# A change to a kernel

A Trainium2 kernel in Tile for eight cores. Each change is traced through the code before it is run; then its result is given, and at the end why.

## The inputs

From the reference program:

~~~python
kernel_name = 'mk_xattn_seq_d1_seqx_r4_04629a'
~~~

The reference program's inputs, by name, type and shape, before any split over the cores:

~~~text
x: bfloat16 [4, 1024, 256]
ctx_1024: bfloat16 [4, 77, 256]
L0_xattn_sa_ln_g: bfloat16 [256]
L0_xattn_sa_ln_b: bfloat16 [256]
L0_xattn_sa_in_w: bfloat16 [768, 256]
L0_xattn_sa_in_b: bfloat16 [768]
L0_xattn_sa_out_w: bfloat16 [256, 256]
L0_xattn_sa_out_b: bfloat16 [256]
L0_xattn_ca_q_ln_g: bfloat16 [256]
L0_xattn_ca_q_ln_b: bfloat16 [256]
L0_xattn_ca_kv_ln_g: bfloat16 [256]
L0_xattn_ca_kv_ln_b: bfloat16 [256]
L0_xattn_ca_in_w: bfloat16 [768, 256]
L0_xattn_ca_in_b: bfloat16 [768]
L0_xattn_ca_out_w: bfloat16 [256, 256]
L0_xattn_ca_out_b: bfloat16 [256]
L0_xattn_moe_ln_g: bfloat16 [256]
L0_xattn_moe_ln_b: bfloat16 [256]
L0_xattn_router_w: bfloat16 [8, 256]
L0_xattn_router_b: bfloat16 [8]
L0_xattn_e_fc1_w: bfloat16 [8, 1024, 256]
L0_xattn_e_fc1_b: bfloat16 [8, 1024]
L0_xattn_e_fc2_w: bfloat16 [8, 256, 1024]
L0_xattn_e_fc2_b: bfloat16 [8, 256]
~~~

## The kernel

This version passes the check below.

~~~python
import concourse.bass as bass
import concourse.tile as tile
from concourse import mybir
from concourse.masks import make_identity
BF = mybir.dt.bfloat16
F32 = mybir.dt.float32
U32 = mybir.dt.uint32
I32 = mybir.dt.int32
F16 = mybir.dt.float16
ACT = mybir.ActivationFunctionType
ALU = mybir.AluOpType
AX = mybir.AxisListType
P = 128
D = 256
S = 1024
OWN = 512
H = 16
NE = 8
FF = 1024
KC = 77
BLK = 64
NBLK = 24
NPAIR = NBLK // 2
SLOTS = BLK * NBLK
PRE = "L0_xattn_"
def input_shard_spec():
    b = ("core_a", "core_b")
    return {"x": (b, None, None), "ctx_1024": (b, None, None)}
def kernel(tc, ins, outs):
    nc = tc.nc
    w = {k[len(PRE):]: v for k, v in ins.items() if k.startswith(PRE)}
    with (
        tc.sbuf_pool(name="const", bufs=1) as cp,
        tc.sbuf_pool(name="work", bufs=2) as wp,
        tc.psum_pool(name="psum", bufs=1) as pp,
    ):
        Kernel(nc, tc, ins, w, outs[0], cp, wp, pp).run()
class SaUnit:
    def __init__(self, k, t, hq, kc):
        self.k, self.t, self.hq, self.kc = k, t, hq, kc
    def scores(self):
        k, kc = self.k, self.kc
        self.sc = k.big()
        for b in range(2):
            k.nc.tensor.matmul(self.sc[:, b, :].rearrange("p (h q) -> p h q", h=4), k.kT[:, self.hq, kc * P:(kc + 1) * P],
                               k.qM[:, self.hq, 4 * b:4 * b + 4, self.t * P:(self.t + 1) * P], start=True, stop=True)
    def exp(self):
        self.ex = self.k.wp.tile([P, 2, 512], BF, name="ex", tag="ex", bufs=4)
        self.k.nc.scalar.activation(self.ex[:], self.sc[:], ACT.Exp, scale=0.25)
    def av(self):
        k, kc, hq = self.k, self.kc, self.hq
        e = self.ex[:].rearrange("p a b -> p (a b)")
        if kc == 0:
            k.sa_acc = k.acc((P, 8, 32))
            k.nc.tensor.matmul(k.sa_acc[:].rearrange("p a b -> p (a b)"), k.zero[0:1, 0:P], k.zero[0:1, 0:256], start=True, stop=False)
        for h in range(8):
            k.nc.tensor.matmul(k.sa_acc[:, h, 0:17], e[:, h * P:(h + 1) * P], k.V[:, kc, hq * 8 + h, :], start=False, stop=kc == 7 and h == 7)
        if kc == 7:
            k.normalize(0, self.t, hq, k.sa_acc, k.a_tok)
            if hq == 1:
                k.side.append(k.chain(self.t))
class CaUnit:
    def __init__(self, k, t, hq, q2T):
        self.k, self.t, self.hq, self.q2T, self.done = k, t, hq, q2T, False
    def scores(self):
        k = self.k
        self.sc = k.big()
        f = self.sc[:].rearrange("p a b -> p (a b)")
        for h in range(8):
            k.nc.tensor.matmul(f[:KC, h * P:(h + 1) * P], k.k2M[:, self.hq, h, :], self.q2T[:, self.hq, :], start=True, stop=True)
    def exp(self):
        self.ex = self.k.wp.tile([P, 2, 512], BF, name="ex", tag="ex", bufs=4)
        self.k.nc.scalar.activation(self.ex[:KC], self.sc[:KC], ACT.Exp, scale=0.25)
    def av(self):
        k = self.k
        acc = k.misc((P, 8, 32))
        e = self.ex[:].rearrange("p a b -> p (a b)")
        for h in range(8):
            k.nc.tensor.matmul(acc[:, h, 0:17], e[:KC, h * P:(h + 1) * P], k.V2[:KC, self.hq * 8 + h, :], start=True, stop=True)
        k.normalize(1, self.t, self.hq, acc, k.a2_tok)
        self.done = True
class Kernel:
    def __init__(self, nc, tc, ins, w, out, cp, wp, pp):
        self.nc, self.tc, self.ins, self.w, self.out = nc, tc, ins, w, out
        self.cp, self.wp, self.pp = cp, wp, pp
        self.halves = pp.tile([P, 2, 256], F32, name="halves")
        self.turn = 0
    def big(self, shape=(P, 2, 512), dt=F32):
        return self.pp.tile(list(shape), dt, name="big", tag="big", bufs=3)
    def acc(self, shape=(P, 512), dt=F32):
        return self.pp.tile(list(shape), dt, name="acc", tag="acc", bufs=1)
    def misc(self, shape=(P, 256), dt=F32):
        self.turn = 1 - self.turn
        a = self.halves[:, self.turn, :]
        n = 1
        for d in shape[1:]:
            n *= d
        if dt != F32:
            a = a.bitcast(dt)
        a = a[0:shape[0], 0:n]
        if len(shape) == 3:
            a = a.rearrange("p (a b) -> p a b", a=shape[1])
        return a
    def const(self, shape, dt, name):
        return self.cp.tile(list(shape), dt, name=name)
    def run(self):
        self.load()
        E = mybir.EngineType
        with self.tc.manual_schedule(engines={E.PE, E.Activation, E.DVE, E.Pool}):
            self.start()
            self.attention()
            self.moe()
            self.gather()
    def load(self):
        nc, w = self.nc, self.w
        const = self.const
        x, ctx = self.ins["x"], self.ins["ctx_1024"]
        early = self.early = const([P, 3, 2048], BF, "early")
        self.xs = early[:, 0, :].rearrange("p (t d) -> p t d", t=8)
        self.vecE = const([3, D], BF, "vecE")
        self.vecL = const([7, D], BF, "vecL")
        self.wT = {nm: const([P, 2, 3 * D], BF, f"{nm}_wT") for nm in ("sa", "ca")}
        self.woT = {nm: const([P, 2, D], BF, f"{nm}_woT") for nm in ("sa", "ca")}
        self.bc = {}
        for nm in ("sa", "ca"):
            self.bc[nm, "v"] = const([P, D], BF, f"{nm}_vb")
            self.bc[nm, "o"] = const([P, D], BF, f"{nm}_ob")
        self.rb = const([P, NE], BF, "rb")
        self.rw = const([NE, D], BF, "rw")
        self.b1 = const([NE, FF], BF, "b1")
        self.b2 = const([NE, D], BF, "b2")
        self.cx = const([P, D], BF, "cx")
        self.w1T = const([P, NE, 2, FF], BF, "w1T")
        self.w2T = const([P, NE, 8, D], BF, "w2T")
        for i, k in enumerate(("sa_ln_g", "sa_ln_b")):
            nc.scalar.dma_start(out=self.vecE[i:i + 1, :], in_=w[k][:].unsqueeze(0))
        nc.scalar.dma_start(out=self.vecE[2:3, :], in_=w["sa_in_b"][0:256].unsqueeze(0))
        nc.scalar.preload_act_table_set("natural_log_exp_and_others")
        dma = nc.sync.dma_start
        for hf in range(2):
            dma(out=self.xs[:, hf * 4:(hf + 1) * 4, :], in_=x[0, hf * 512:(hf + 1) * 512, :].rearrange("(t p) d -> p t d", p=P))
        nc.sync.dma_start_transpose(self.wT["sa"][:], w["sa_in_w"][:, :])
        dma(out=self.bc["sa", "v"][:], in_=w["sa_in_b"][512:768].partition_broadcast(P))
        dma(out=self.cx[:KC, :], in_=ctx[0, :, :])
        for i, k in enumerate(("ca_q_ln_g", "ca_q_ln_b", "ca_kv_ln_g", "ca_kv_ln_b", "moe_ln_g", "moe_ln_b")):
            dma(out=self.vecL[i:i + 1, :], in_=w[k][:].unsqueeze(0))
        dma(out=self.vecL[6:7, :], in_=w["ca_in_b"][0:256].unsqueeze(0))
        nc.sync.dma_start_transpose(self.wT["ca"][:], w["ca_in_w"][:, :])
        dma(out=self.bc["ca", "v"][:], in_=w["ca_in_b"][512:768].partition_broadcast(P))
        dma(out=self.bc["sa", "o"][:], in_=w["sa_out_b"][:].partition_broadcast(P))
        dma(out=self.bc["ca", "o"][:], in_=w["ca_out_b"][:].partition_broadcast(P))
        nc.sync.dma_start_transpose(self.woT["sa"][:], w["sa_out_w"][:, :])
        nc.sync.dma_start_transpose(self.woT["ca"][:], w["ca_out_w"][:, :])
        dma(out=self.rb[:], in_=w["router_b"][:].partition_broadcast(P))
        dma(out=self.rw[:], in_=w["router_w"][:, :])
        dma(out=self.b1[:], in_=w["e_fc1_b"][:, :])
        dma(out=self.b2[:], in_=w["e_fc2_b"][:, :])
        for e in range(NE):
            nc.sync.dma_start_transpose(self.w1T[:, e], w["e_fc1_w"][e, :, :])
            nc.sync.dma_start_transpose(self.w2T[:, e], w["e_fc2_w"][e, :, :])
    def start(self):
        nc, const = self.nc, self.const
        pid = nc.partition_id()
        self.half = half = pid % 2
        self.ident = const([P, P], BF, "ident")
        make_identity(nc, self.ident[:])
        self.eps = const([P, 1], F32, "eps")
        nc.gpsimd.memset(self.eps[:], 1e-5)
        self.mask = const([P, 8], F32, "mask")
        nc.gpsimd.memset(self.mask[:], 1.0)
        nc.gpsimd.affine_select(out=self.mask[:], in_=self.mask[:], pattern=[[-16, 8]], compare_op=ALU.is_ge, fill=0.0, base=0, channel_multiplier=1)
        nc.gpsimd.affine_select(out=self.mask[:], in_=self.mask[:], pattern=[[16, 8]], compare_op=ALU.is_ge, fill=0.0, base=15, channel_multiplier=-1)
        self.V = const([P, 8, H, 17], BF, "V")
        nc.gpsimd.memset(self.V[:, :, :, 16:17], 1.0)
        self.iota8 = const([P, NE], F32, "iota8")
        nc.gpsimd.iota(self.iota8[:], [[1, NE]], base=0, channel_multiplier=0, allow_small_or_imprecise_dtypes=True)
        self.iotaS = const([P, SLOTS], F16, "iotaS")
        nc.gpsimd.iota(self.iotaS[:], [[1, SLOTS]], base=0, channel_multiplier=0, allow_small_or_imprecise_dtypes=True)
        self.ones = const([P, P], BF, "ones")
        nc.gpsimd.memset(self.ones[:], 1.0)
        self.upper = const([P, P], BF, "upper")
        nc.gpsimd.affine_select(out=self.upper[:], in_=self.ones[:], pattern=[[1, P]], compare_op=ALU.is_ge, fill=0.0, base=-1, channel_multiplier=-1)
        self.prefix = const([NE, 2, NE], BF, "prefix")
        nc.gpsimd.memset(self.prefix[:], float(BLK))
        nc.gpsimd.affine_select(out=self.prefix[:, 0, :], in_=self.prefix[:, 0, :], pattern=[[1, NE]], compare_op=ALU.is_ge, fill=0.0, base=-1, channel_multiplier=-1)
        nc.gpsimd.affine_select(out=self.prefix[:, 1, :], in_=self.prefix[:, 1, :], pattern=[[1, NE]], compare_op=ALU.is_ge, fill=0.0, base=0, channel_multiplier=-1)
        self.iotaB = const([NE, NBLK], F32, "iotaB")
        nc.gpsimd.iota(self.iotaB[:], [[BLK, NBLK]], base=0, channel_multiplier=0, allow_small_or_imprecise_dtypes=True)
        self.iotaP = const([P, NPAIR], F32, "iotaP")
        nc.gpsimd.iota(self.iotaP[:], [[P, NPAIR]], base=0, channel_multiplier=1, allow_small_or_imprecise_dtypes=True)
        self.V2 = const([P, H, 17], BF, "V2")
        nc.gpsimd.memset(self.V2[:, :, 16:17], 1.0)
        self.zero = const([P, 512], BF, "zero")
        nc.vector.memset(self.zero[:], 0.0)
        xh = self.early[:, 1, :].rearrange("p (t d) -> p t d", t=8)
        nst = const([P, 8, 2], F32, "nst")
        mv = const([P, 8, 2], F32, "mv0")
        rs = const([P, 8], F32, "rs0")
        junk = const([P, D], F32, "junk")
        hT = self.hT = self.early[:, 2, :].rearrange("p (c s) -> p c s", c=2)
        lnE = self.lnE = const([P, 2, 3], F32, "lnE")
        self.kT = const([P, 2, S], BF, "kT")
        self.qc = const([P, 2, OWN], BF, "qc")
        self.qM = const([P, 2, 8, OWN], BF, "qM")
        warm = self.big()
        for i in range(10):
            nc.tensor.matmul(warm[:, i % 2, :], self.zero[:, 0:P], self.zero[:], start=True, stop=True)
        def act_stats(t):
            nc.scalar.activation(junk[:], self.xs[:, t, :], ACT.Identity, scale=-1.0 / D, accum_out=nst[:, t, 0:1])
            nc.scalar.activation(junk[:], self.xs[:, t, :], ACT.Square, bias=nst[:, t, 0:1], accum_out=nst[:, t, 1:2])
        def xhat(t):
            if t < 6:
                nc.vector.tensor_scalar(xh[:, t, :], self.xs[:, t, :], mv[:, t, 0:1], rs[:, t:t + 1], ALU.subtract, ALU.mult)
            else:
                nc.vector.tensor_scalar(xh[:, t, :], self.xs[:, t, :], nst[:, t, 0:1], rs[:, t:t + 1], ALU.add, ALU.mult)
        def tr_half(hf):
            ps = self.big((P, 2, 512), BF)
            for t in range(4):
                for dc in range(2):
                    nc.tensor.transpose(ps[:, dc, t * P:(t + 1) * P], xh[:, hf * 4 + t, dc * P:(dc + 1) * P], self.ident[:])
            return ps
        def evac_half(hf, ps):
            dst = hT[:, :, hf * 512:(hf + 1) * 512]
            nc.vector.tensor_scalar(dst[:, 0], ps[:, 0, :], lnE[:, 0, 0:1], lnE[:, 0, 1:2], ALU.mult, ALU.add)
            nc.scalar.activation(dst[:, 1], ps[:, 1, :], ACT.Identity, scale=lnE[:, 1, 0:1], bias=lnE[:, 1, 1:2])
        act_stats(6)
        self.stats_many([self.xs[:, t, :] for t in range(4)], [mv[:, t, :] for t in range(4)])
        self.rstd(rs[:, 0:4], mv[:, 0:4, 1])
        act_stats(7)
        ps = self.misc((P, 2, 4), BF)
        for dc in range(2):
            nc.tensor.transpose(ps[:, dc, 0:3], self.vecE[:, dc * P:(dc + 1) * P], self.ident[:3, :3])
        self.stats_many([self.xs[:, t, :] for t in (4, 5)], [mv[:, t, :] for t in (4, 5)])
        self.rstd(rs[:, 4:6], mv[:, 4:6, 1])
        self.rstd(rs[:, 6:8], nst[:, 6:8, 1], scale=1.0 / D)
        for t in range(4):
            xhat(t)
        nc.vector.tensor_copy(lnE[:], ps[:, :, 0:3])
        p0 = tr_half(0)
        xhat(4)
        xhat(5)
        evac_half(0, p0)
        xhat(6)
        xhat(7)
        p1 = tr_half(1)
        evac_half(1, p1)
        k0 = self.k_mm(0, 0, self.big())
        self.q_proj(0, 0, 256)
        k1 = self.k_mm(0, 1, self.big())
        nc.scalar.activation(self.kT[:, 0, 0:512], k0[:, 0, :], ACT.Copy)
        self.q_mask(0, 0, 256, range(0, 6))
        for h in range(6, 8):
            nc.scalar.activation(self.qM[:, 0, h, 0:256], self.qc[:, 0, 0:256], ACT.Copy, scale=self.mask[:, h:h + 1])
        nc.vector.tensor_copy(self.kT[:, 0, 512:1024], k1[:, 0, :])
        self.xbo = const([P, 4, D], F32, "xbo")
        for t in range(4):
            nc.gpsimd.tensor_tensor(self.xbo[:, t, :], self.xs[:, bass.ds(half * 4 + t, 1), :].rearrange("p a d -> p (a d)"), self.bc["sa", "o"][:], ALU.add)
    def stats_many(self, xs, mvs):
        sts = []
        for xa in xs:
            st = self.wp.tile([P, 6], F32, name="st", tag="st", bufs=8)
            self.nc.vector.bn_stats(st[:], xa)
            sts.append(st)
        for st, mv in zip(sts, mvs):
            self.nc.vector.bn_aggr(mv, st[:])
    def stats(self, xa, mv, p=P):
        st = self.wp.tile([P, 6], F32, name="st", tag="st", bufs=8)
        self.nc.vector.bn_stats(st[:p], xa)
        self.nc.vector.bn_aggr(mv, st[:p])
    def rstd(self, r, var, scale=1.0, p=P):
        self.nc.scalar.activation(r, var, ACT.Ln, bias=self.eps[:p, 0:1], scale=scale)
        self.nc.scalar.activation(r, r, ACT.Exp, scale=-0.5)
    def k_mm(self, g, hf, ps):
        for dc in range(2):
            self.nc.tensor.matmul(ps[:, 0, :], self.wT["sa"][:, dc, D + g * P:D + (g + 1) * P], self.hT[:, dc, hf * 512:(hf + 1) * 512], start=dc == 0, stop=dc == 1)
        return ps
    def k_proj(self, g, c0):
        ps = self.misc()
        for dc in range(2):
            self.nc.tensor.matmul(ps[:], self.wT["sa"][:, dc, D + g * P:D + (g + 1) * P], self.hT[:, dc, c0:c0 + 256], start=dc == 0, stop=dc == 1)
        self.nc.vector.tensor_copy(self.kT[:, g, c0:c0 + 256], ps[:])
    def q_proj(self, g, c0, n):
        nc = self.nc
        ps = self.misc()
        for dc in range(2):
            nc.tensor.matmul(ps[:, :n], self.wT["sa"][:, dc, g * P:(g + 1) * P], self.hT[:, dc, bass.ds(self.half * OWN + c0, n)], start=dc == 0, stop=dc == 1)
        nc.vector.tensor_scalar(self.qc[:, g, c0:c0 + n], ps[:, :n], self.lnE[:, g, 2:3], None, ALU.add)
    def q_mask(self, g, c0, n, heads, eng=None):
        for h in heads:
            (eng or self.nc.vector).tensor_scalar(self.qM[:, g, h, c0:c0 + n], self.qc[:, g, c0:c0 + n], self.mask[:, h:h + 1], None, ALU.mult)
    def v_proj(self, kt):
        nc = self.nc
        ps = self.misc()
        for dc in range(2):
            nc.tensor.matmul(ps[:, :D], self.hT[:, dc, kt * P:(kt + 1) * P], self.wT["sa"][:, dc, 2 * D:3 * D], start=dc == 0, stop=dc == 1)
        nc.vector.tensor_tensor(self.V[:, kt, :, 0:16], ps[:, :D].rearrange("p (h r) -> p h r", r=16),
                                self.bc["sa", "v"][:].rearrange("p (h r) -> p h r", r=16), ALU.add)
    def background(self):
        nc, const = self.nc, self.const
        for kt in range(2, 8):
            yield lambda: self.v_proj(kt)
        for c0 in range(0, S, 256):
            yield lambda: self.k_proj(1, c0)
        yield lambda: self.q_proj(1, 0, 256)
        yield lambda: self.q_mask(1, 0, 256, range(4))
        yield lambda: self.q_mask(1, 0, 256, range(4, 8))
        for g in range(2):
            yield lambda: self.q_proj(g, 256, 256)
            for hh in range(4):
                yield lambda: self.q_mask(g, 256, 256, range(2 * hh, 2 * hh + 2))
        self.lnL = const([P, 2, 7], F32, "lnL")
        def vecs():
            ps = self.misc((P, 2, 8), BF)
            for dc in range(2):
                nc.tensor.transpose(ps[:, dc, 0:7], self.vecL[:, dc * P:(dc + 1) * P], self.ident[:7, :7])
            nc.vector.tensor_copy(self.lnL[:], ps[:, :, 0:7])
        yield vecs
        ch = const([P, D], BF, "ch")
        cT = const([P, 2, KC], BF, "cT")
        cmv = const([P, 2], F32, "cmv")
        crs = const([P, 1], F32, "crs")
        yield lambda: self.stats(self.cx[:KC, :], cmv[:KC, :], KC)
        yield None
        yield None
        def ctx_x():
            self.rstd(crs[:KC], cmv[:KC, 1:2], p=KC)
            nc.vector.tensor_scalar(ch[:KC, :], self.cx[:KC, :], cmv[:KC, 0:1], crs[:KC, 0:1], ALU.subtract, ALU.mult)
        yield ctx_x
        def ctx_t():
            ps = self.misc((P, 2, KC + 3), BF)
            for dc in range(2):
                nc.tensor.transpose(ps[:, dc, :KC], ch[:KC, dc * P:(dc + 1) * P], self.ident[:KC, :KC])
            for dc in range(2):
                nc.vector.tensor_scalar(cT[:, dc, :], ps[:, dc, :KC], self.lnL[:, dc, 2:3], self.lnL[:, dc, 3:4], ALU.mult, ALU.add)
        yield ctx_t
        kc2 = const([P, 2, KC], BF, "kc2")
        self.k2M = const([P, 2, 8, KC], BF, "k2M")
        def ctx_k():
            ps = self.misc((P, 2, 128))
            for g in range(2):
                for dc in range(2):
                    nc.tensor.matmul(ps[:, g, :KC], self.wT["ca"][:, dc, D + g * P:D + (g + 1) * P], cT[:, dc, :], start=dc == 0, stop=dc == 1)
            nc.vector.tensor_copy(kc2[:], ps[:, :, :KC])
        yield ctx_k
        def ctx_v():
            ps = self.misc()
            for dc in range(2):
                nc.tensor.matmul(ps[:KC, :D], cT[:, dc, :], self.wT["ca"][:, dc, 2 * D:3 * D], start=dc == 0, stop=dc == 1)
            nc.vector.tensor_tensor(self.V2[:KC, :, 0:16], ps[:KC, :D].rearrange("p (h r) -> p h r", r=16),
                                    self.bc["ca", "v"][:KC, :].rearrange("p (h r) -> p h r", r=16), ALU.add)
        yield ctx_v
        def k2mask(g):
            for h in range(8):
                nc.gpsimd.tensor_scalar(self.k2M[:, g, h, :], kc2[:, g, :], self.mask[:, h:h + 1], None, ALU.mult)
        yield lambda: k2mask(0)
        yield lambda: k2mask(1)
        self.rwT = const([P, 2, NE], BF, "rwT")
        def small():
            ps = self.misc((P, 128), BF)
            for dc in range(2):
                nc.tensor.transpose(ps[:, dc * NE:(dc + 1) * NE], self.rw[:, dc * P:(dc + 1) * P], self.ident[:NE, :NE])
            nc.vector.tensor_copy(self.rwT[:], ps[:, 0:2 * NE].rearrange("p (c e) -> p c e", c=2))
        yield small
    def attention(self):
        nc, const = self.nc, self.const
        for nm, dt in (("x2", F32), ("x2o", F32), ("x3", F32)):
            setattr(self, nm, const([P, 4, D], dt, nm))
        self.h3T = const([P, 2, OWN], BF, "h3T")
        self.a_tok = const([P, 4, H, 16], BF, "a_tok")
        self.a2_tok = const([P, 4, H, 16], BF, "a2_tok")
        self.gate = const([P, 4, NE], BF, "gate")
        self.pick = const([P, 2, 4, NE], F32, "pick")
        self.A = const([P, 4, NE], BF, "A")
        self.rank = const([P, 4, NE], F32, "rank")
        self.xm = const([P, 4, D], BF, "xm")
        self.den = const([P, 2, 4, H], F32, "den")
        self.rcp = const([P, 2, 4, H], F32, "rcp")
        order = ((0, 0), (1, 0), (0, 1), (1, 1), (2, 0), (2, 1), (3, 0), (3, 1))
        self.stream = [SaUnit(self, t, hq, kc) for t, hq in order for kc in range(8)]
        self.stream.reverse()
        self.urgent = []
        self.side = [self.background()]
        self.fifo = []
        for i in range(3):
            self.issue()
            if i < 2:
                self.v_proj(i)
        while self.fifo or self.side:
            if self.fifo:
                u = self.fifo.pop(0)
                u.exp()
                self.issue()
                u.av()
            for g in list(self.side):
                step = next(g, self)
                if step is self:
                    self.side.remove(g)
                elif step is not None:
                    step()
            if not self.fifo:
                self.issue()
    def issue(self):
        if self.urgent:
            u = self.urgent.pop(0)
        elif self.stream:
            u = self.stream.pop()
        else:
            return
        u.scores()
        self.fifo.append(u)
    def normalize(self, which, t, hq, acc, dst):
        nc = self.nc
        den = self.den[:, which, t, hq * 8:hq * 8 + 8]
        rcp = self.rcp[:, which, t, hq * 8:hq * 8 + 8]
        nc.vector.reciprocal(rcp, acc[:, :, 16])
        nc.vector.tensor_tensor(dst[:, t, hq * 8:hq * 8 + 8, :], acc[:, :, 0:16], rcp.unsqueeze(2).broadcast_to([P, 8, 16]), ALU.mult)
        nc.vector.tensor_copy(den, acc[:, :, 16])
    def chain(self, t):
        nc, wp = self.nc, self.wp
        st = {}
        q0 = t * P
        def tr(src):
            ps = self.misc((P, 2, P), BF)
            for dc in range(2):
                nc.tensor.transpose(ps[:, dc, :], src[:, dc * P:(dc + 1) * P], self.ident[:])
            st["ps"] = ps
        def tr_a(src):
            tr(src[:, t].rearrange("p h r -> p (h r)"))
            aT = wp.tile([P, 2, P], BF, name="aT", tag="aT", bufs=2)
            nc.vector.tensor_copy(aT[:], st["ps"][:])
            st["aT"] = aT
        def outp(nm, res, dst):
            ps = self.misc((P, D))
            for dc in range(2):
                nc.tensor.matmul(ps[:], st["aT"][:, dc, :], self.woT[nm][:, dc, :], start=dc == 0, stop=dc == 1)
            nc.vector.tensor_tensor(dst[:, t, :], ps[:], res[:, t, :], ALU.add)
            mv = wp.tile([P, 2], F32, name="mv", tag="mv", bufs=2)
            self.stats(dst[:, t, :], mv[:])
            st["mv"] = mv
        def xhat(src):
            r = wp.tile([P, 1], F32, name="rstd", tag="rstd", bufs=2)
            self.rstd(r[:], st["mv"][:, 1:2])
            xh = self.xm[:, t, :]
            nc.vector.tensor_scalar(xh, src[:, t, :], st["mv"][:, 0:1], r[:], ALU.subtract, ALU.mult)
            st["xh"] = xh
        def tr_h(dst, i):
            tr(st["xh"])
            for dc in range(2):
                nc.vector.tensor_scalar(dst(dc), st["ps"][:, dc, :], self.lnL[:, dc, i:i + 1], self.lnL[:, dc, i + 1:i + 2], ALU.mult, ALU.add)
        yield None
        yield lambda: tr_a(self.a_tok)
        yield lambda: outp("sa", self.xbo, self.x2)
        yield None
        yield None
        yield lambda: xhat(self.x2)
        nc.gpsimd.tensor_tensor(self.x2o[:, t, :], self.x2[:, t, :], self.bc["ca", "o"][:], ALU.add)
        h2T = wp.tile([P, 2, P], BF, name="h2T", tag="h2T", bufs=2)
        yield lambda: tr_h(lambda dc: h2T[:, dc, :], 0)
        q2T = wp.tile([P, 2, P], BF, name="q2T", tag="q2T", bufs=2)
        def q2p():
            ps = self.misc((P, 2, P))
            for g in range(2):
                for dc in range(2):
                    nc.tensor.matmul(ps[:, g, :], self.wT["ca"][:, dc, g * P:(g + 1) * P], h2T[:, dc, :], start=dc == 0, stop=dc == 1)
            for g in range(2):
                nc.vector.tensor_scalar(q2T[:, g, :], ps[:, g, :], self.lnL[:, g, 6:7], None, ALU.add)
        yield q2p
        yield None
        us = [CaUnit(self, t, hq, q2T) for hq in range(2)]
        self.urgent += us
        while not us[1].done:
            yield None
        yield None
        yield lambda: tr_a(self.a2_tok)
        yield lambda: outp("ca", self.x2o, self.x3)
        yield None
        yield None
        yield lambda: xhat(self.x3)
        yield lambda: tr_h(lambda dc: self.h3T[:, dc, q0:q0 + P], 4)
        lg = wp.tile([P, NE], F32, name="lg", tag="lg", bufs=2)
        mx = wp.tile([P, 8], F32, name="mx", tag="mx", bufs=2)
        ix = wp.tile([P, 8], U32, name="ix", tag="ix", bufs=2)
        ixf = wp.tile([P, 2], F32, name="ixf", tag="ixf", bufs=2)
        d = wp.tile([P, 4], F32, name="dd", tag="dd", bufs=2)
        g1 = wp.tile([P, NE], F32, name="g1", tag="g1", bufs=2)
        def logits():
            ps = self.misc()
            for dc in range(2):
                nc.tensor.matmul(ps[:, :NE], self.h3T[:, dc, t * P:(t + 1) * P], self.rwT[:, dc, :], start=dc == 0, stop=dc == 1)
            nc.vector.tensor_tensor(lg[:], ps[:, :NE], self.rb[:], ALU.add)
            nc.vector.max_with_indices(mx[:], ix[:], lg[:])
            nc.vector.tensor_copy(ixf[:], ix[:, 0:2])
            nc.vector.tensor_tensor(d[:, 0:1], mx[:, 1:2], mx[:, 0:1], ALU.subtract)
            for k in range(2):
                nc.vector.tensor_scalar(self.pick[:, k, t, :], self.iota8[:], ixf[:, k:k + 1], None, ALU.is_equal)
            nc.vector.tensor_tensor(self.A[:, t, :], self.pick[:, 0, t, :], self.pick[:, 1, t, :], ALU.add)
        yield logits
        yield None
        yield None
        def gates():
            nc.scalar.activation(d[:, 1:2], d[:, 0:1], ACT.Exp)
            ps = self.misc((P, NE))
            nc.tensor.matmul(ps[:], self.upper[:], self.A[:, t, :], start=True, stop=t == 0)
            for k in range(t):
                nc.tensor.matmul(ps[:], self.ones[:], self.A[:, k, :], start=False, stop=k == t - 1)
            nc.vector.tensor_copy(self.rank[:, t, :], ps[:])
            nc.vector.tensor_scalar(d[:, 2:3], d[:, 1:2], 1.0, None, ALU.add)
            nc.vector.reciprocal(d[:, 2:3], d[:, 2:3])
            nc.vector.tensor_tensor(d[:, 3:4], d[:, 1:2], d[:, 2:3], ALU.mult)
            nc.vector.tensor_scalar(g1[:], self.pick[:, 0, t, :], d[:, 2:3], None, ALU.mult)
            nc.vector.scalar_tensor_tensor(self.gate[:, t, :], self.pick[:, 1, t, :], d[:, 3:4], g1[:], ALU.mult, ALU.add)
        yield gates
    def moe(self):
        nc, const, wp = self.nc, self.const, self.wp
        nc.scalar.preload_act_table_set("gelu_and_others")
        cnt = self.misc((NE, 1))
        for t in range(4):
            nc.tensor.matmul(cnt, self.A[:, t, :], self.ones[:, 0:1], start=t == 0, stop=t == 3)
        cn = const([NE, 1], F32, "cn")
        nc.vector.tensor_copy(cn[:], cnt)
        more = const([NE, NBLK], F32, "more")
        nc.vector.tensor_scalar(more[:], self.iotaB[:], cn[:], None, ALU.is_lt)
        nb = const([NE, 1], F32, "nb")
        nc.vector.tensor_reduce(nb[:], more[:], axis=AX.X, op=ALU.add)
        nbb = const([NE, 1], BF, "nbb")
        nc.vector.tensor_copy(nbb[:], nb[:])
        pre = const([NE, 2, NE], BF, "pre")
        nc.vector.tensor_scalar(pre[:], self.prefix[:], nb[:], None, ALU.mult)
        ps = self.misc((P, 2, NE))
        nc.tensor.matmul(ps.rearrange("p a b -> p (a b)"), self.ones[0:NE, :], pre[:].rearrange("p a b -> p (a b)"), start=True, stop=True)
        ps2 = self.misc((NE, 2))
        for i in range(2):
            nc.tensor.matmul(ps2[:, i:i + 1], self.prefix[:, i, :], nbb[:], start=True, stop=True)
        lim = const([P, 2, NE], F32, "lim")
        nc.vector.tensor_copy(lim[:], ps)
        nc.vector.tensor_tensor(self.rank[:], self.rank[:], lim[:, 0:1, :].broadcast_to([P, 4, NE]), ALU.add)
        sel = const([P, 2, 4, NE], F32, "sel")
        nc.vector.tensor_tensor(sel[:], self.pick[:], self.rank[:].unsqueeze(1).broadcast_to([P, 2, 4, NE]), ALU.mult)
        slot = const([P, 2, 4], F32, "slot")
        nc.vector.tensor_reduce(slot[:], sel[:], axis=AX.X, op=ALU.add)
        disp = self.qM[:].rearrange("p a b c -> p (a b c)")[:, 0:4 * SLOTS].rearrange("p (t s) -> p t s", t=4)
        comb = self.early[:].rearrange("p a b -> p (a b)").rearrange("p (n t k) -> p n t k", n=NPAIR, t=4)
        xd = [const([P, 2, 512], BF, f"xd{g}") for g in range(3)]
        hot = const([NE, SLOTS], BF, "hot")
        tmp = const([NE, 512], BF, "hottmp")
        own = const([NE, 2], F32, "own")
        def dispatch(g):
            cs = slice(g * 512, (g + 1) * 512)
            for t in range(4):
                nc.vector.tensor_scalar(disp[:, t, cs], self.iotaS[:, cs], slot[:, 0, t:t + 1], None, ALU.is_equal)
                nc.vector.scalar_tensor_tensor(disp[:, t, cs], self.iotaS[:, cs], slot[:, 1, t:t + 1], disp[:, t, cs], ALU.is_equal, ALU.add)
                nc.sync.dma_start_transpose(comb[:, 4 * g:4 * g + 4, t, :], disp[:, t, cs])
            ps = self.big()
            for t in range(4):
                for dc in range(2):
                    nc.tensor.matmul(ps[:, dc, :], self.xm[:, t, dc * P:(dc + 1) * P], disp[:, t, cs], start=t == 0, stop=t == 3)
            nc.vector.tensor_scalar(xd[g][:, 0, :], ps[:, 0, :], self.lnL[:, 0, 4:5], self.lnL[:, 0, 5:6], ALU.mult, ALU.add)
            nc.scalar.activation(xd[g][:, 1, :], ps[:, 1, :], ACT.Identity, scale=self.lnL[:, 1, 4:5], bias=self.lnL[:, 1, 5:6])
        dispatch(0)
        nc.vector.tensor_copy(own[:], ps2)
        for g in range(3):
            cs = slice(g * 512, (g + 1) * 512)
            nc.vector.tensor_scalar(tmp[:], self.iotaS[0:NE, cs], own[:, 1:2], None, ALU.is_lt)
            nc.vector.scalar_tensor_tensor(hot[:, cs], self.iotaS[0:NE, cs], own[:, 0:1], tmp[:], ALU.is_ge, ALU.mult)
        past = const([1, NBLK, NE], F32, "past")
        nc.vector.tensor_tensor(past[:], self.iotaB[0:1, :].unsqueeze(2).broadcast_to([1, NBLK, NE]), lim[0:1, 1:2, :].broadcast_to([1, NBLK, NE]), ALU.is_ge)
        be = const([1, NBLK], F32, "be")
        nc.vector.tensor_reduce(be[:], past[:], axis=AX.X, op=ALU.add)
        bei = const([1, NBLK], I32, "bei")
        nc.vector.tensor_scalar(bei[:], be[:], float(NE - 1), None, ALU.min)
        _, ex = nc.values_load_multi_w_load_instructions(bei[0:1, :], engines=(mybir.EngineType.PE,), min_val=0, max_val=NE - 1)
        gps = self.misc((P, NPAIR, NE))
        mine = const([P, NPAIR, NE], F32, "mine")
        under = const([P, NPAIR, NE], F32, "under")
        ip = self.iotaP[:].unsqueeze(2).broadcast_to([P, NPAIR, NE])
        nc.vector.tensor_tensor(mine[:], ip, lim[:, 0:1, :].broadcast_to([P, NPAIR, NE]), ALU.is_ge)
        nc.vector.tensor_tensor(under[:], ip, lim[:, 1:2, :].broadcast_to([P, NPAIR, NE]), ALU.is_lt)
        nc.vector.tensor_tensor(mine[:], mine[:], under[:], ALU.mult)
        gsl = const([P, NPAIR], F32, "gsl")
        y = self.big((P, 2, 2, 256))
        gT = const([NE, OWN], BF, "gT")
        h1 = [const([P, 8, 512], BF, f"h1{g}") for g in range(2)]
        def fc1(g):
            for c2 in range(4):
                pb = self.big()
                for cc in range(2):
                    c = c2 * 2 + cc
                    nc.tensor.matmul(pb[:, cc, :], self.b1[:, c * P:(c + 1) * P], hot[:, g * 512:(g + 1) * 512], start=True, stop=False)
                    for b in range(8):
                        for dc in range(2):
                            nc.tensor.matmul(pb[:, cc, b * BLK:(b + 1) * BLK],
                                             self.w1T[:, bass.ds(ex[g * 8 + b], 1), dc, c * P:(c + 1) * P].rearrange("p a f -> p (a f)"),
                                             xd[g][:, dc, b * BLK:(b + 1) * BLK], start=False, stop=b == 7 and dc == 1)
                nc.scalar.activation(h1[g % 2][:, 2 * c2:2 * c2 + 2, :], pb[:], ACT.Gelu)
        def gates(g):
            for b in range(4 * g, 4 * g + 4):
                for t in range(4):
                    nc.tensor.matmul(gps[:, b, :], disp[:, t, b * P:(b + 1) * P], self.gate[:, t, :], start=t == 0, stop=t == 3)
            cs = slice(4 * g, 4 * g + 4)
            nc.vector.tensor_tensor(under[:, cs, :], gps[:, cs, :], mine[:, cs, :], ALU.mult)
            nc.vector.tensor_reduce(gsl[:, cs], under[:, cs, :], axis=AX.X, op=ALU.add)
        def fc2(g):
            for b in range(4):
                pair = g * 4 + b
                ps = self.acc((P, 2, P))
                for k in range(2):
                    for dc in range(2):
                        for c in range(8):
                            nc.tensor.matmul(ps[:, dc, k * BLK:(k + 1) * BLK],
                                             self.w2T[:, bass.ds(ex[2 * pair + k], 1), c, dc * P:(dc + 1) * P].rearrange("p a f -> p (a f)"),
                                             h1[g % 2][:, c, b * P + k * BLK:b * P + (k + 1) * BLK], start=c == 0, stop=c == 7)
                eT = wp.tile([P, 2, P], BF, name="eT", tag="eT", bufs=2)
                nc.scalar.activation(eT[:], ps[:], ACT.Copy)
                ps = self.misc((P, D), BF)
                for dc in range(2):
                    nc.tensor.transpose(ps[:, dc * P:(dc + 1) * P], eT[:, dc, :], self.ident[:])
                eo = wp.tile([P, D], BF, name="eo", tag="eo", bufs=4)
                nc.vector.tensor_scalar(eo[:], ps, gsl[:, pair:pair + 1], None, ALU.mult)
                for t in range(4):
                    nc.tensor.matmul(y[:, t // 2, t % 2, :], comb[:, pair, t, :], eo[:], start=False, stop=pair == NPAIR - 1 and t % 2 == 1)
        for k in range(2):
            nc.tensor.matmul(y[:, k].rearrange("p a b -> p (a b)"), self.zero[0:1, 0:P], self.zero[0:1, :], start=True, stop=False)
        gates(0)
        fc1(0)
        dispatch(1)
        gates(1)
        ps3 = self.misc((NE, OWN), BF)
        for t in range(4):
            nc.tensor.transpose(ps3[:, t * P:(t + 1) * P], self.gate[:, t, :], self.ident[:])
        nc.vector.tensor_copy(gT[:], ps3)
        for t in range(4):
            nc.tensor.matmul(y[:, t // 2, t % 2, :], gT[:, t * P:(t + 1) * P], self.b2[:], start=False, stop=False)
        fc1(1)
        fc2(0)
        dispatch(2)
        gates(2)
        fc1(2)
        fc2(1)
        fc2(2)
        self.yb = const([P, 4, D], BF, "yb")
        for t in range(4):
            nc.vector.tensor_tensor(self.yb[:, t, :], y[:, t // 2, t % 2, :], self.x3[:, t, :], ALU.add)
    def gather(self):
        nc, tc = self.nc, self.tc
        every = self.w1T[:].rearrange("p e c f -> p e (c f)")[:, :, 0:1024]
        with tc.collective(replica_groups=[list(range(8))], shared_outs=[every], sems=1) as cc:
            (recv,) = cc.sems
            inc = cc.remote_dma_broadcast_einops(every, self.yb[:].rearrange("p t d -> p (t d)"), remote_sem=recv, repeat="R p f -> S p R f")
            cc.wait_inc(recv, inc, acquire=[every])
        for r in range(8):
            nc.sync.dma_start(out=self.out[r // 2, (r % 2) * 512:(r % 2 + 1) * 512, :].rearrange("(t p) d -> p t d", p=P),
                              in_=every[:, r, :].rearrange("p (t d) -> p t d", t=4))
~~~

## The check

Each version is built for the chip and then run in the instruction-level simulator with its race detector on. The run must end, and the outputs must be finite and agree with the reference within bounds. A version can fail by a data race, a semaphore race, a deadlock, NaN or inf, wrong values, a read of memory that it has not written, or a refusal by the build. The simulator fills memory that was never written with NaN and refuses most reads of bytes that still belong to an earlier tile. Tile gives a tile its slot at its first write; tiles of one tag take their slots in the order in which the code first writes them, while other ready work may be reordered; a deadlock over slots is found when the kernel is built.

## Change 1, to the kernel above

~~~diff
--- before.py
+++ after.py
@@ -363,8 +363,9 @@
         yield small
     def attention(self):
         nc, const = self.nc, self.const
-        for nm, dt in (("x2", F32), ("x2o", F32), ("x3", F32)):
-            setattr(self, nm, const([P, 4, D], dt, nm))
+        self.x2 = self.xbo
+        self.x2o = const([P, 4, D], F32, "x2o")
+        self.x3 = self.x2o
         self.h3T = const([P, 2, OWN], BF, "h3T")
         self.a_tok = const([P, 4, H, 16], BF, "a_tok")
         self.a2_tok = const([P, 4, H, 16], BF, "a2_tok")
@@ -540,35 +541,40 @@
         nc.vector.tensor_reduce(slot[:], sel[:], axis=AX.X, op=ALU.add)
         disp = self.qM[:].rearrange("p a b c -> p (a b c)")[:, 0:4 * SLOTS].rearrange("p (t s) -> p t s", t=4)
         comb = self.early[:].rearrange("p a b -> p (a b)").rearrange("p (n t k) -> p n t k", n=NPAIR, t=4)
-        xd = [const([P, 2, 512], BF, f"xd{g}") for g in range(3)]
-        hot = const([NE, SLOTS], BF, "hot")
+        xd = const([P, 2, SLOTS], BF, "xd")
+        spare = self.qM[:].rearrange("p a b c -> p (a b c)")[0:NE, 4 * SLOTS:]
+        hot = spare[:, 0:SLOTS]
         tmp = const([NE, 512], BF, "hottmp")
         own = const([NE, 2], F32, "own")
+        def onehot(g, t):
+            cs = slice(g * 512, (g + 1) * 512)
+            nc.vector.tensor_scalar(disp[:, t, cs], self.iotaS[:, cs], slot[:, 0, t:t + 1], None, ALU.is_equal)
+            nc.vector.scalar_tensor_tensor(disp[:, t, cs], self.iotaS[:, cs], slot[:, 1, t:t + 1], disp[:, t, cs], ALU.is_equal, ALU.add)
+            nc.sync.dma_start_transpose(comb[:, 4 * g:4 * g + 4, t, :], disp[:, t, cs])
         def dispatch(g):
             cs = slice(g * 512, (g + 1) * 512)
-            for t in range(4):
-                nc.vector.tensor_scalar(disp[:, t, cs], self.iotaS[:, cs], slot[:, 0, t:t + 1], None, ALU.is_equal)
-                nc.vector.scalar_tensor_tensor(disp[:, t, cs], self.iotaS[:, cs], slot[:, 1, t:t + 1], disp[:, t, cs], ALU.is_equal, ALU.add)
-                nc.sync.dma_start_transpose(comb[:, 4 * g:4 * g + 4, t, :], disp[:, t, cs])
             ps = self.big()
-            for t in range(4):
-                for dc in range(2):
+            for dc in range(2):
+                for t in range(4):
                     nc.tensor.matmul(ps[:, dc, :], self.xm[:, t, dc * P:(dc + 1) * P], disp[:, t, cs], start=t == 0, stop=t == 3)
-            nc.vector.tensor_scalar(xd[g][:, 0, :], ps[:, 0, :], self.lnL[:, 0, 4:5], self.lnL[:, 0, 5:6], ALU.mult, ALU.add)
-            nc.scalar.activation(xd[g][:, 1, :], ps[:, 1, :], ACT.Identity, scale=self.lnL[:, 1, 4:5], bias=self.lnL[:, 1, 5:6])
-        dispatch(0)
-        nc.vector.tensor_copy(own[:], ps2)
-        for g in range(3):
-            cs = slice(g * 512, (g + 1) * 512)
-            nc.vector.tensor_scalar(tmp[:], self.iotaS[0:NE, cs], own[:, 1:2], None, ALU.is_lt)
-            nc.vector.scalar_tensor_tensor(hot[:, cs], self.iotaS[0:NE, cs], own[:, 0:1], tmp[:], ALU.is_ge, ALU.mult)
+            nc.vector.tensor_scalar(xd[:, 0, cs], ps[:, 0, :], self.lnL[:, 0, 4:5], self.lnL[:, 0, 5:6], ALU.mult, ALU.add)
+            nc.scalar.activation(xd[:, 1, cs], ps[:, 1, :], ACT.Identity, scale=self.lnL[:, 1, 4:5], bias=self.lnL[:, 1, 5:6])
+        for t in range(4):
+            onehot(0, t)
         past = const([1, NBLK, NE], F32, "past")
         nc.vector.tensor_tensor(past[:], self.iotaB[0:1, :].unsqueeze(2).broadcast_to([1, NBLK, NE]), lim[0:1, 1:2, :].broadcast_to([1, NBLK, NE]), ALU.is_ge)
         be = const([1, NBLK], F32, "be")
         nc.vector.tensor_reduce(be[:], past[:], axis=AX.X, op=ALU.add)
         bei = const([1, NBLK], I32, "bei")
         nc.vector.tensor_scalar(bei[:], be[:], float(NE - 1), None, ALU.min)
-        _, ex = nc.values_load_multi_w_load_instructions(bei[0:1, :], engines=(mybir.EngineType.PE,), min_val=0, max_val=NE - 1)
+        dispatch(0)
+        E = mybir.EngineType
+        _, ex = nc.values_load_multi_w_load_instructions(bei[0:1, :], engines=(E.DVE, E.Activation), min_val=0, max_val=NE - 1)
+        nc.vector.tensor_copy(own[:], ps2)
+        for g in range(3):
+            cs = slice(g * 512, (g + 1) * 512)
+            nc.vector.tensor_scalar(tmp[:], self.iotaS[0:NE, cs], own[:, 1:2], None, ALU.is_lt)
+            nc.vector.scalar_tensor_tensor(hot[:, cs], self.iotaS[0:NE, cs], own[:, 0:1], tmp[:], ALU.is_ge, ALU.mult)
         gps = self.misc((P, NPAIR, NE))
         mine = const([P, NPAIR, NE], F32, "mine")
         under = const([P, NPAIR, NE], F32, "under")
@@ -578,20 +584,28 @@
         nc.vector.tensor_tensor(mine[:], mine[:], under[:], ALU.mult)
         gsl = const([P, NPAIR], F32, "gsl")
         y = self.big((P, 2, 2, 256))
-        gT = const([NE, OWN], BF, "gT")
-        h1 = [const([P, 8, 512], BF, f"h1{g}") for g in range(2)]
-        def fc1(g):
-            for c2 in range(4):
-                pb = self.big()
-                for cc in range(2):
-                    c = c2 * 2 + cc
-                    nc.tensor.matmul(pb[:, cc, :], self.b1[:, c * P:(c + 1) * P], hot[:, g * 512:(g + 1) * 512], start=True, stop=False)
-                    for b in range(8):
-                        for dc in range(2):
-                            nc.tensor.matmul(pb[:, cc, b * BLK:(b + 1) * BLK],
-                                             self.w1T[:, bass.ds(ex[g * 8 + b], 1), dc, c * P:(c + 1) * P].rearrange("p a f -> p (a f)"),
-                                             xd[g][:, dc, b * BLK:(b + 1) * BLK], start=False, stop=b == 7 and dc == 1)
-                nc.scalar.activation(h1[g % 2][:, 2 * c2:2 * c2 + 2, :], pb[:], ACT.Gelu)
+        gT = spare[:, SLOTS:SLOTS + OWN]
+        w1s, w2s, h1 = {}, {}, {}
+        def stage(b):
+            w1s[b] = wp.tile([P, 2, FF], BF, name="w1s", tag="w1s", bufs=3)
+            w2s[b] = wp.tile([P, 8, D], BF, name="w2s", tag="w2s", bufs=5)
+            nc.vector.tensor_copy(w1s[b][:], self.w1T[:, bass.ds(ex[b], 1), :, :].rearrange("p a c f -> p (a c) f"))
+            src = self.w2T[:, bass.ds(ex[b], 1), :, :].rearrange("p a c f -> p (a c) f")
+            if b % 2:
+                nc.scalar.activation(w2s[b][:], src, ACT.Copy)
+            else:
+                nc.vector.tensor_copy(w2s[b][:], src)
+        def fc1(j):
+            pb = self.big((P, 2, 8, BLK))
+            for k in range(2):
+                b = 2 * j + k
+                bs = slice(b * BLK, (b + 1) * BLK)
+                for c in range(8):
+                    nc.tensor.matmul(pb[:, k, c, :], self.b1[:, c * P:(c + 1) * P], hot[:, bs], start=True, stop=False)
+                    for dc in range(2):
+                        nc.tensor.matmul(pb[:, k, c, :], w1s[b][:, dc, c * P:(c + 1) * P], xd[:, dc, bs], start=False, stop=dc == 1)
+            h1[j] = wp.tile([P, 2, 8, BLK], BF, name="h1", tag="h1", bufs=3)
+            nc.scalar.activation(h1[j][:], pb[:], ACT.Gelu)
         def gates(g):
             for b in range(4 * g, 4 * g + 4):
                 for t in range(4):
@@ -599,44 +613,49 @@
             cs = slice(4 * g, 4 * g + 4)
             nc.vector.tensor_tensor(under[:, cs, :], gps[:, cs, :], mine[:, cs, :], ALU.mult)
             nc.vector.tensor_reduce(gsl[:, cs], under[:, cs, :], axis=AX.X, op=ALU.add)
-        def fc2(g):
-            for b in range(4):
-                pair = g * 4 + b
-                ps = self.acc((P, 2, P))
+        def fc2(j):
+            ps = self.acc((P, D))
+            for c in range(8):
                 for k in range(2):
-                    for dc in range(2):
-                        for c in range(8):
-                            nc.tensor.matmul(ps[:, dc, k * BLK:(k + 1) * BLK],
-                                             self.w2T[:, bass.ds(ex[2 * pair + k], 1), c, dc * P:(dc + 1) * P].rearrange("p a f -> p (a f)"),
-                                             h1[g % 2][:, c, b * P + k * BLK:b * P + (k + 1) * BLK], start=c == 0, stop=c == 7)
-                eT = wp.tile([P, 2, P], BF, name="eT", tag="eT", bufs=2)
-                nc.scalar.activation(eT[:], ps[:], ACT.Copy)
-                ps = self.misc((P, D), BF)
-                for dc in range(2):
-                    nc.tensor.transpose(ps[:, dc * P:(dc + 1) * P], eT[:, dc, :], self.ident[:])
-                eo = wp.tile([P, D], BF, name="eo", tag="eo", bufs=4)
-                nc.vector.tensor_scalar(eo[:], ps, gsl[:, pair:pair + 1], None, ALU.mult)
-                for t in range(4):
-                    nc.tensor.matmul(y[:, t // 2, t % 2, :], comb[:, pair, t, :], eo[:], start=False, stop=pair == NPAIR - 1 and t % 2 == 1)
+                    nc.tensor.matmul(ps[64 * k:64 * k + 64, :], h1[j][:, k, c, :], w2s[2 * j + k][:, c, :], start=c == 0, stop=c == 7, tile_position=(0, 64 * k))
+            eo = wp.tile([P, D], BF, name="eo", tag="eo", bufs=4)
+            nc.vector.tensor_scalar(eo[:], ps[:], gsl[:, j:j + 1], None, ALU.mult)
+            return eo
+        def combine(j, eo):
+            for t in range(4):
+                nc.tensor.matmul(y[:, t // 2, t % 2, :], comb[:, j, t, :], eo[:], start=False, stop=j == NPAIR - 1 and t % 2 == 1)
         for k in range(2):
             nc.tensor.matmul(y[:, k].rearrange("p a b -> p (a b)"), self.zero[0:1, 0:P], self.zero[0:1, :], start=True, stop=False)
+        stage(0)
+        stage(1)
         gates(0)
-        fc1(0)
-        dispatch(1)
-        gates(1)
-        ps3 = self.misc((NE, OWN), BF)
-        for t in range(4):
-            nc.tensor.transpose(ps3[:, t * P:(t + 1) * P], self.gate[:, t, :], self.ident[:])
-        nc.vector.tensor_copy(gT[:], ps3)
-        for t in range(4):
-            nc.tensor.matmul(y[:, t // 2, t % 2, :], gT[:, t * P:(t + 1) * P], self.b2[:], start=False, stop=False)
-        fc1(1)
-        fc2(0)
-        dispatch(2)
-        gates(2)
-        fc1(2)
-        fc2(1)
-        fc2(2)
+        eos = {}
+        for j in range(NPAIR):
+            fc1(j)
+            if j == 0:
+                ps3 = self.misc((NE, OWN), BF)
+                for t in range(4):
+                    nc.tensor.transpose(ps3[:, t * P:(t + 1) * P], self.gate[:, t, :], self.ident[:])
+                nc.vector.tensor_copy(gT, ps3)
+                for t in range(4):
+                    nc.tensor.matmul(y[:, t // 2, t % 2, :], gT[:, t * P:(t + 1) * P], self.b2[:], start=False, stop=False)
+            if j + 1 < NPAIR:
+                stage(2 * j + 2)
+                stage(2 * j + 3)
+            g, r = j // 4, j % 4
+            if g < 2:
+                for t in ((0, 1), (2,), (3,), ())[r]:
+                    onehot(g + 1, t)
+                if r == 3:
+                    dispatch(g + 1)
+                    gates(g + 1)
+            if j > 0:
+                eos[j - 1] = fc2(j - 1)
+            if j > 1:
+                combine(j - 2, eos[j - 2])
+        eos[NPAIR - 1] = fc2(NPAIR - 1)
+        combine(NPAIR - 2, eos[NPAIR - 2])
+        combine(NPAIR - 1, eos[NPAIR - 1])
         self.yb = const([P, 4, D], BF, "yb")
         for t in range(4):
             nc.vector.tensor_tensor(self.yb[:, t, :], y[:, t // 2, t % 2, :], self.x3[:, t, :], ALU.add)
~~~

### Trace

1. Hunks in order.
- Hunk 1: `x2` aliases `xbo`; `x3` aliases `x2o`.
- Hunk 2: one `xd` [P,2,1536]; `hot` becomes a view of `qM`; `onehot` is split from `dispatch`; `ex` is loaded on DVE and Activation instead of PE; the `own` copy and `hot` loop move after `dispatch(0)`.
- Hunk 3: `gT` becomes a view of `qM`; new tags `w1s` (bufs 3), `w2s` (bufs 5), `h1` (bufs 3); `fc1` works per pair in a `big` tile [P,2,8,64].
- Hunk 4: `fc2` writes `acc` [P,256] in two partition halves; `eT` and its transposes go; a 12-trip pipeline touches `big`, `acc`, `halves`, `eo`.

2. Aliases. `outp("sa", xbo, x2)` computes `dst[:, t] = ps + res[:, t]` in place over identical bytes. `xbo[:, t]` has no other reader. For `x2o`: written by GpSimd from `x2`, then `outp("ca")` overwrites the same slice in place, and the final `yb` add reads the x3 value. Exact overlap with an elementwise op keeps the values.

3. `qM` views. `qM` holds 2×8×512 = 8192 elements per partition. `disp` takes 0:6144, `hot` 6144:7680, `gT` 7680:8192. The ranges are disjoint and in bounds. The last attention reads of `qM` are traced before `moe`, on the same tile. `hot` is fully written by the three-trip loop before `fc1(0)`; `gT` is written at j=0 just before its matmuls.

4. `halves` turns. `cnt` takes half X, `ps` half Y, `ps2` X, `gps` Y, `ps3` X. `dispatch` uses `big`, so the sequence is unchanged. `tensor_copy(own[:], ps2)` precedes `ps3` in code. With the `misc` call removed from `fc2`, nothing else lands on `gps`. `gates(g)` writes its groups one after another and reads them at once, so bank-wide bit clearing harms no open group.

5. `w1s` slots, bufs 3. stage(0), stage(1) take two slots. At j=0, after `fc1(0)`, stage(2) takes the third; stage(3) needs the slot of `w1s[0]`, whose readers are the `fc1(0)` matmuls, already traced. At j=5, stage(12) and stage(13) need `w1s[9]` and `w1s[10]`, read by `fc1(4)` and `fc1(5)`. At j=10, stage(22) and (23) need 19 and 20, read by `fc1(9)` and `fc1(10)`. Every wait points backwards.

6. `w2s` slots, bufs 5. Readers of `w2s[2j]`, `w2s[2j+1]` are the `fc2(j)` matmuls, traced at the end of trip j+1.
- Before the loop: tiles 0, 1.
- j=0: tiles 2, 3; four live, no `fc2` yet.
- j=1: stage(4) takes the fifth slot. stage(5) is the sixth tile, traced before `fc2(0)`, and needs a slot that only `fc2(0)` frees.
Does that forward wait close a cycle? For odd b the line is `nc.scalar.activation(w2s[b][:], src, ACT.Copy)`, so the waiting instruction is on ScalarE.

7. What `fc2(0)` needs, taking code order per engine under `manual_schedule`. PE order at j=1: `fc1(1)`, then `fc2(0)`; `onehot` has no PE work, and r=1 brings no `dispatch`. `fc2(0)` reads `h1[0]` (Gelu at j=0) and `w2s[0]`, `w2s[1]`, all earlier than the blocked copy. `fc1(1)` needs `w1s[2]`, `w1s[3]`, `xd`, `hot`, also earlier. The `acc` slot is free since attention. So `fc2(0)` runs, frees tiles 0 and 1, and the copy into `w2s[5]` proceeds. Trip 1 has no cycle.

8. j=2. stage(6) on DVE is the seventh tile and reuses the slot of tile 1, freed by `fc2(0)`, traced earlier. stage(7) on ScalarE needs the slot of tile 2, freed by `fc2(1)`, traced later in this trip. `fc2(1)` needs the single `acc` slot, released by `eo` of pair 0 on DVE at j=1; DVE reaches it without ScalarE's copy. `h1[1]` comes from the j=1 Gelu, ahead of stage(5). No cycle here either.

9. j=3, where r=3. ScalarE order: Gelu(3), copy into `w2s[9]`, then the `xd[:, 1, cs]` activation of `dispatch(1)`. `w2s[9]` needs the slot of tile 4: tiles 4 to 8 fill the five slots, and the earliest release is `fc2(2)`. PE order: `fc1(3)`, `dispatch(1)` matmuls, `gates(1)`, `fc2(2)`. Can PE reach `fc2(2)`?
- `big` has 3 slots; `y` holds one, leaving two. Order of use: pb(2), pb(3), dispatch `ps`, pb(4). Dispatch `ps` takes the slot of pb(2), released by Gelu(2), earlier.
- `gates(1)` needs `disp` group 1, written by `onehot` at j=0 (t 0, 1), j=1 (t 2), j=2 (t 3), and bank `halves`, last read by DVE at j=0.
- `fc2(2)` needs `h1[2]`, `w2s[4]`, `w2s[5]` and `acc`, released by `eo` of pair 1 at j=2.
PE reaches `fc2(2)` with nothing from behind the blocked copy. pb(4) needs the slot of pb(3), released by Gelu(3). pb(5) needs the dispatch slot, released by the `xd` activation once the copy has passed. j=7 repeats this shape with tile 17 and `fc2(6)`. The last forward wait, tile 23 on `fc2(9)` at j=10, resolves likewise.

10. First use of `y`. It is first written by the zero matmuls after `dispatch(0)`; two `big` tiles live, pb(0) is third. `h1` bufs 3: `h1[j]` reuses `h1[j-3]`, read at trip j-2. `eo` bufs 4: pair j is written at trip j+1 and combined at trip j+2, so at most two live.

11. `fc1` accumulation. `pb[:, k]` is 512 fp32, one bank. Each (k, c) group runs start, dc 0, dc 1 to completion before the next start, which clears bits and leaves data. `b1[:, cP:(c+1)P]` is [8,128] against `hot[:, bs]` [8,64]: contraction over 8 experts, output [128,64].

12. `fc2` accumulation. The k=0 and k=1 groups interleave, each with `start=c == 0`, in one bank. The Trainium skill, "PSUM — Partial Sum Buffer", states that the zero region covers only the quadrants written, and that groups in different quadrants are independent. k=0 writes partitions 0–63, k=1 writes 64–127. Both use row position 0, so these are column tiles, and `tile_position=(0, 64 * k)` matches the output start. lhsT [128 f, 64 slots] times [128 f, 256] gives slot rows; partition p is slot 128j+p, matching `gsl[:, j]` and `comb[:, j]`.

13. Register offsets. `ex[b]` is used on DVE (all `w1s`, even `w2s`) and ScalarE (odd `w2s`), both in `engines`. PE no longer uses it. The dynamic operand is an SBUF read at a `ds` of size 1 on the expert dim. The Trainium skill does not say whether 24 values on these engines fit the registers. Copy is present in every table set, per the Trainium skill, "ScalarE: Activation LUTs".

14. SBUF per partition. Added: `w1s` 12288, `w2s` 20480, `h1` 6144, total 38912. Removed: `x2`, `x3` 8192, `hot` 3072, `gT` 1024, old `h1` 16384, `eT` 1024, total 29696. Growth is 9216. Constants now: early 12288, vecE/vecL 1024, wT 6144, woT 2048, bc 2048, rw 512, b1 2048, b2 512, cx 512, w1T/w2T 65536, V 4352, iotaS 3072, ident/ones/upper 768, V2 544, zero 1024, junk 1024, kT 4096, qc 2048, qM 16384, xbo/x2o 8192, ch/cT/kc2 1128, k2M 2464, h3T/a_tok/a2_tok/xm/yb 10240, xd 6144, tmp 1024, past/mine/under 1536, den/rcp 1024, small about 2500: near 160200. Work pool: ex 8192, new tags 38912, eo 2048, aT/h2T/q2T 3072, small about 800: near 53000. Total near 213200 against about 212992 usable. Correction: aT/h2T/q2T are 512 bytes × 2 × 3 = 3072, as counted. The sum sits at the limit, within the error of the small items and padding.

15. Weighing. No race, cycle or wrong index is traced. The `w2s[9]` forward wait closes through `fc2(2)`. The space total lands at or just over the limit, and padding only adds to it; that is met first, at build. The forecast is a refusal for space, with a pass close behind.

Verdict before the run: the build refuses it (chance of passing: 42 in 100).

### Result

The version passed the check.

## Why change 1 passed

A near version was refused by the build:

~~~text
ValueError: Not enough space for pool "work" with 51.75 kb per partition, max_allocated=0 in MemoryType.SB. There was 47.78125 kb per partition left
Pool allocated at kernel.py:40
~~~

From that version to this one:

~~~diff
--- before.py
+++ after.py
@@ -543,5 +543,6 @@
         comb = self.early[:].rearrange("p a b -> p (a b)").rearrange("p (n t k) -> p n t k", n=NPAIR, t=4)
         xd = const([P, 2, SLOTS], BF, "xd")
-        hot = const([NE, SLOTS], BF, "hot")
+        spare = self.qM[:].rearrange("p a b c -> p (a b c)")[0:NE, 4 * SLOTS:]
+        hot = spare[:, 0:SLOTS]
         tmp = const([NE, 512], BF, "hottmp")
         own = const([NE, 2], F32, "own")
@@ -584,5 +585,5 @@
         gsl = const([P, NPAIR], F32, "gsl")
         y = self.big((P, 2, 2, 256))
-        gT = const([NE, OWN], BF, "gT")
+        gT = spare[:, SLOTS:SLOTS + OWN]
         w1s, w2s, h1 = {}, {}, {}
         def stage(b):
@@ -636,5 +637,5 @@
                 for t in range(4):
                     nc.tensor.transpose(ps3[:, t * P:(t + 1) * P], self.gate[:, t, :], self.ident[:])
-                nc.vector.tensor_copy(gT[:], ps3)
+                nc.vector.tensor_copy(gT, ps3)
                 for t in range(4):
                     nc.tensor.matmul(y[:, t // 2, t % 2, :], gT[:, t * P:(t + 1) * P], self.b2[:], start=False, stop=False)
~~~

The tightest place is SBUF space. The rule, from the message, is that the `const` and `work` pools must fit together in one partition.

With each tile rounded up to 32 bytes, `work` holds `ex` 8192, `w1s` 12288, `w2s` 20480, `h1` 6144, `eo` 2048, `aT`/`h2T`/`q2T` 3072 and small tags 768. That is 52992 bytes, the 51.75 kb of the message. The near version had 47.78125 kb left, or 48928 bytes, which is 4064 short.

It allocated `hot` (3072 bytes) and `gT` (1024 bytes) as their own `const` tiles. Both have 8 partitions but cost those bytes on every partition. The lines `hot = spare[:, 0:SLOTS]` and `gT = spare[:, SLOTS:SLOTS + OWN]` free 4096 bytes, leaving 53024 for a pool of 52992, a margin of 32 bytes.

The reuse is sound. `qM` holds 8192 elements per partition: `disp` takes 0:6144, `hot` 6144:7680 and `gT` 7680:8192. The attention reads of `qM` are traced before `moe` on the same tile, and both views are written before they are read.

The other risk, the sixth `w2s` tile waiting on a later `fc2`, closes because that copy runs on ScalarE and `fc2` needs nothing queued behind it. A run on the chip: not run.

The trace in hindsight. Step 14 went wrong at "small about 2500: near 160200". With the total at the limit, that item was estimated rather than added up. The small `const` tiles, all printed, sum to 2048 bytes at 32-byte rounding. `cT` and `kc2` add 24 bytes of padding to the 157736 listed. `const` is then 159808, and with `work` at 52992 the total is 212800. That is under the roughly 212992 (208 KiB) given by the Trainium skill, "SBUF — State Buffer". The message implies 212832, which is 160 less, and the total still fits.

Step 15 compounded it with "padding only adds to it": the estimated total, near 213200, already stood about 400 bytes above the padded sum of 212800. Step 1 was wrong that the `own` copy and the `hot` loop move after `dispatch(0)`: they already followed it. What moved is that `past`, `be` and `bei` now come before `dispatch(0)`, and `own` and `hot` now follow the `ex` load. This had no bearing on the verdict. Steps 2 to 13 hold on recount. Step 3 showed `disp`, `hot` and `gT` filling `qM` exactly, and step 14 counted those 4096 bytes as removed, but neither step saw that they decide the fit.

To carry over. When a change adds multi-buffered staging tags and moves small tiles into spare bytes of an existing tile, and the SBUF total lands within a kilobyte of the limit, add every tile in bytes with its padding before forecasting a refusal. A rounded "small items" figure can be larger than the margin.
